# A change to a kernel

A Trainium2 kernel in raw Bass. Each change is traced through the code before it is run; then its result is given, and at the end why.

## The inputs

From the reference program:

~~~python
kernel_name = 'mk_macaron_d1_jaxref_r2_6da5e8'
~~~

The reference program's inputs, by name, type and shape:

~~~text
L0_attn_x: float32 [8, 1024, 512]
L0_attn_Wq: float32 [512, 512]
L0_attn_bq: float32 [512]
L0_attn_Wk: float32 [512, 512]
L0_attn_bk: float32 [512]
L0_attn_Wv: float32 [512, 512]
L0_attn_bv: float32 [512]
L0_attn_Wo: float32 [512, 512]
L0_attn_bo: float32 [512]
L0_ffn_w_router: float32 [512, 32]
L0_ffn_w_gate: float32 [32, 512, 512]
L0_ffn_w_up: float32 [32, 512, 512]
L0_ffn_w_down: float32 [32, 512, 512]
~~~

## The kernel

This version passes the check below. Parts that the changes do not touch are left out, as marked.

~~~python
import concourse.bass as bass
from concourse import mybir
from contextlib import ExitStack
F32 = mybir.dt.float32
F32R = mybir.dt.float32r
BF16 = mybir.dt.bfloat16
I32 = mybir.dt.int32
U32 = mybir.dt.uint32
ALU = mybir.AluOpType
ACT = mybir.ActivationFunctionType
AX = mybir.AxisListType
P = 128
B, L, D = 8, 1024, 512
T = B * L
NH, HD = 16, 32
E, F = 32, 512
# ... lines 17 to 20 left out
KD = D // P
KF = F // P
TJ = 4
GROUP = TJ * P
NG = T // GROUP
# ... lines 26 to 28 left out
BANK = 512
def past(count):
    return max(count, 0) if isinstance(count, int) else count
# ... lines 32 to 48 left out
    def pair(i, more=True):
        body(i, 0, (i, 1), (i + 1, 0) if more else None)
        body(i, 1, (i + 1, 0) if more else None, (i + 1, 1) if more else None)
# ... lines 52 to 56 left out
    def pair(i, left=2):
        rs = [(i + k // 2, k % 2) if k // 2 <= left else None for k in range(6)]
        body(i, 0, rs[0:5])
        body(i, 1, rs[1:6])
# ... lines 61 to 78 left out
class Chain:
    def __init__(self, sem, steps):
        self.sem, self.steps = sem, steps
# ... lines 82 to 89 left out
class Space:
    def __init__(self, nc, name):
        self.nc, self.name, self.ctx, self.sems = nc, name, ExitStack(), []
    def sb(self, name, shape, dt=F32):
        return self.ctx.enter_context(self.nc.sbuf_tensor(f"{self.name}_{name}", shape, dt))
    def ps(self, name, shape, dt=F32):
        return self.ctx.enter_context(self.nc.psum_tensor(f"{self.name}_{name}", shape, dt))
    def bank(self, name, n):
        return self.ps(name, [P, BANK])[:, 0:n]
    def sem(self, name):
        self.sems.append(self.ctx.enter_context(self.nc.semaphore(f"{self.name}_{name}")))
        return self.sems[-1]
    def pair(self, make, name, *a):
        return [make(f"{name}_{i}", *a) for i in range(2)]
# ... lines 104 to 107 left out
            if b != a + 1:
                self.nc.vector.sem_clear(range(lo, a + 1))
                lo = b
        self.nc.all_engine_barrier(sem_only=True)
# ... lines 112 to 117 stand in the diff
    return nc.tensor.matmul(out, lhs[1], rhs[0], start=False, stop=stop)
def tiles(ap):
    return ap.rearrange("(j p) n -> p j n", p=P)
def route(nc, name, moved, x_in, wr, cst, base_out, table, attn=None):
    S = Space(nc, name)
    sb, ps, sem = S.sb, S.ps, S.sem
    NX = 5 if attn else 6
    NA = 3
    with S.ctx:
        ident = sb("ident", [P, P])
# ... lines 128 to 163 left out
        seen = sb("seen", [P, E])
        slot_i = S.pair(sb, "slot_i", [P, TR], I32)
        pay = S.pair(sb, "pay", [P, TR, META], I32)
        tp = S.pair(ps, "tp", [P, KD, P])
        logits = S.bank("logits", TR * E).rearrange("p (j e) -> p j e", e=E)
        posp = S.bank("posp", TR * E).rearrange("p (j e) -> p j e", e=E)
        s_const = sem("s_const")
        s_memset = sem("s_memset")
# ... lines 172 to 201 left out
        if attn:
            ao_in, woT, bo = attn
            bo_sb = sb("bo", [P, D])
            wraw = sb("wraw", [P, KD, D])
            wo = S.pair(sb, "wo", [P, KD, D], F32R)
            ao = [S.pair(sb, f"ao{b}", [P, KD, GROUP], F32R) for b in range(NA)]
# ... lines 208 to 222 left out
        def _(sp):
            def load(r):
                sp.wait_ge(s_tp, past((TJ + 1) * (r - NX + 1) - 1))
                sp.wait_ge(s_base, past(TJ * (r - NX + 1)))
                sp.dma_start(x[r % NX][:, :, :], x_ap(x_in, r)).then_inc(s_x[r % NX], 16)
# ... lines 228 to 286 left out
        def _(act):
# ... lines 288 to 306 left out
            def bases(r, js):
                act.wait_ge(s_lin, 2 * (r + 1))
                act.wait_ge(s_base_stored[r % 2], 16 * (r // 2))
                for j in js:
                    nc.scalar.activation(base[r % 2][:, j, :], x[r % NX][:, j, :], ACT.Identity,
                                         bias=shift[r % 2][:, j:j + 1],
# ... lines 313 to 353 left out
        def _(dve):
# ... lines 355 to 362 left out
            def bias(r):
# ... lines 364 to 423 left out
            def gates(w):
# ... lines 425 to 428 left out
                pick.link(nc.vector.tensor_reduce(out=seen[:, :], in_=onehot[:, :, :].rearrange("p j e -> p e j"),
                                                  axis=AX.X, op=ALU.add))
# ... lines 431 to 509 left out
        def _(pe):
            if attn:
                pe.wait_ge(s_wo, 2)
            def project(r, j):
                n = TJ * r + j
                pe.wait_ge(s_ao[r % NA], 16 * 2 * (r // NA + 1))
                pe.wait_ge(s_x2, past(n - TJ + 1))
                for k in range(KD):
                    last = matmul3(nc, op[j][:, :], [a[:, k, j * P:(j + 1) * P] for a in ao[r % NA]],
                                   [w[:, k, :] for w in wo], k == 0, k == KD - 1)
                last.then_inc(s_op, 1)
            def turn(r, j):
# ... lines 522 to 527 left out
                for k in range(KD):
                    last = nc.tensor.transpose(tp[u % 2][:, k, :], x[r % NX][:, j, k * P:(k + 1) * P], ident[:, :])
                last.then_inc(s_tp, 1)
            def products(r):
# ... lines 532 to 534 left out
                for k in range(KD):
                    for j in range(TJ):
                        last = nc.tensor.matmul(tp[u % 2][j * E:(j + 1) * E, 0, :], wc[:, k, :], xnT[r % 2][j][:, k, :],
# ... lines 538 to 563 left out
            for k in range(KD):
                last = nc.tensor.matmul(posp[:, 0, :], mean_of[:, :], wr_sb[:, k, :], start=k == 0, stop=k == KD - 1)
# ... lines 566 to 602 left out
def experts(nc, name, moved, rows, table, wg, wu, wd, cst):
    S = Space(nc, name)
    sb, ps, sem = S.sb, S.ps, S.sem
    DEPTH = 4
    FULL = C // P
    REST = C - FULL * P
    HALF = D // 2
# ... lines 610 to 612 left out
    with S.ctx:
        ident = sb("ident", [P, P])
# ... lines 615 to 625 left out
        tp = ps("tp", [P, 2, BANK])
# ... lines 627 to 629 left out
        s_const = sem("s_const")
        s_side = sem("s_side")
        s_blank = sem("s_blank")
# ... lines 633 to 757 left out
        def _(act):
# ... lines 759 to 764 left out
            def step(i, b, left):
                e = number(i, b)
                nxt = ahead(i, b, 1)
# ... lines 768 to 785 left out
        def _(dve):
# ... lines 787 to 810 left out
            def step(i, b, left):
                e = number(i, b)
                nxt = ahead(i, b, 1)
                for f in range(KF):
                    n = KF * e + f
                    dve.wait_ge(s_sg, n + 1)
                    dve.wait_ge(s_al, past(n - 1))
# ... lines 818 to 848 left out
        def _(pe):
            pe.wait_ge(s_const, 16)
            def turn(i, b, m):
# ... lines 852 to 859 left out
                nc.tensor.transpose(tp[:, 0, FULL * P:(FULL + 1) * P],
                                    xn[:, FULL * D + m * P:FULL * D + (m + 1) * P], ident[:, :]).then_inc(s_tp, 1)
            def gate_up(i, b):
                e, par = number(i, b), b % 2
                for f in range(KF):
                    n = KF * e + f
                    pe.wait_ge(s_af, past(n - 1))
                    for w, out in ((0, gp), (1, up)):
                        if f == 0:
                            pe.wait_ge(s_lo, 3 * e + w + 1)
                        for m in range(KH):
                            if f == 0 and w == 0:
                                pe.wait_ge(s_xl, KD * e + 2 * m + 2)
                            for h in range(2):
                                k = KH * h + m
                                last = matmul3(nc, out[f % 2][:, :],
# ... lines 876 to 878 left out
                    last.then_inc(s_gu, 1)
            def down(i, b, c):
# ... lines 881 to 884 left out
                pe.wait_ge(s_yc, past(n - 1))
                for f in range(KF):
                    if c == 0:
                        pe.wait_ge(s_al, KF * e + f + 1)
                    last = matmul3(nc, yp[c % 2][:, :],
                                   [a[:, f, c * P:(c + 1) * P] for a in aT],
                                   [s[:, f, :] for s in split[2][par]], f == 0, f == KF - 1)
                last.then_inc(s_y, 1)
            def down_rest(i, b):
# ... lines 894 to 896 left out
                for f in range(KF):
                    for h in range(2):
                        last = nc.tensor.matmul(yp[FULL % 2][h * REST:(h + 1) * REST, 0:HALF],
                                                af[:, f, FULL * P:C], raw[2][par][:, f, h * HALF:(h + 1) * HALF],
                                                start=f == 0, stop=f == KF - 1)
                last.then_inc(s_y, 1)
            def step(i, b, left):
                nxt = ahead(i, b, 1)
# ... lines 905 to 907 left out
                if left:
                    turn(*nxt, 1)
                down(i, b, 1)
                down_rest(i, b)
                if left:
                    gate_up(*nxt)
            for m in range(KH):
# ... lines 915 to 934 stand in the diff
        xa = sb("xa", [P, TJ, D])
        stats = S.pair(sb, "stats", [P, 6])
        mv = sb("mv", [P, TJ, 2])
# ... lines 938 to 953 stand in the diff
        s_wh = sem("s_wh")
        s_w = sem("s_w")
        s_memset = sem("s_memset")
# ... lines 957 to 966 left out
        s_mul = sem("s_mul")
        s_rot = sem("s_rot")
        s_qh = sem("s_qh")
        s_ql = sem("s_ql")
        s_q_stored = [sem(f"s_q_stored{t}") for t in range(NB)]
# ... lines 972 to 980 stand in the diff
        @block.sync
        def _(sp):
            def load(i, par):
                sp.wait_ge(s_xa, past(TJ * (2 * i + par - 1)))
                sp.dma_start(x[par][:, :, :], rows(x_in, i, par)).then_inc(s_x[par], 16)
            def store_q(i, par, t):
                sp.wait_ge(s_ql, NQ * (2 * i + par) + t + 1)
                out = (q_out, k_out)[t // KD]
                g, side = t % KD // 2, t % 2
                for part, s in ((0, qh), (1, ql)):
                    rows_of = out[part, bass.ds(i, 1), g * 2 * P:(g + 1) * 2 * P, par * GROUP:(par + 1) * GROUP].rearrange(
                        "o (h e d) q -> e (o h) d q", e=2, d=HALF)
                    sp.dma_start(rows_of[side], s[t % NB][:, :].bitcast(F32)).then_inc(s_q_stored[t % NB], 16)
            def store_v(i, par, j):
                sp.wait_ge(s_v, TJ * (2 * i + par) + j + 1)
                sp.dma_start(v_out[bass.ds(i, 1), :, par * GROUP + j * P:par * GROUP + (j + 1) * P, :].rearrange(
                    "o g t c -> t (o g) c"), v[j][:, :, :].rearrange("p (g h) c -> p g (h c)", h=2)).then_inc(
                        s_v_stored[j], 16)
            load(0, 0)
            sp.dma_start(ident[:, :], cst["ident"]).then_inc(s_ident, 16)
            for m in ORDER:
                sp.dma_start(wraw[m][:, :, :], wT[m].rearrange("(k p) n -> p k n", p=P)).then_inc(s_wraw[m], 16)
            for m in range(2):
                sp.dma_start(bqk[m][:, :], bias[m]).then_inc(s_const, 16)
            for dst, src in ((cos, cst["cos"]), (sin, cst["sin"])):
# ... lines 1006 to 1014 stand in the diff
                        store_q(i, par, 2 * u - 1)
                    store_v(i, par, u)
                store_q(i, par, NQ - 2)
                store_q(i, par, NQ - 1)
            rounds_ahead(sp, NG, step)
            sp.wait_ge(s_const, 16 * N_CONST)
            for t in range(NB):
# ... lines 1022 to 1027 stand in the diff
            def turn(i, par, u):
                n = NU * (2 * i + par) + u
                pool.wait_ge(s_mul, 4 * n + 3)
                nc.gpsimd.tensor_tensor(out=ac[u % 2][:, :], in0=ac[u % 2][:, :], in1=bs[u % 2][:, :],
                                        op=ALU.subtract).then_inc(s_rot, 1)
                pool.wait_ge(s_mul, 4 * n + 4)
                nc.gpsimd.tensor_tensor(out=bc[u % 2][:, :], in0=bc[u % 2][:, :], in1=as_[u % 2][:, :],
                                        op=ALU.add).then_inc(s_rot, 1)
            def lo_q(i, par, t):
                r = 2 * i + par
                q = (ac, bc)[t % 2][t // 2 % 2]
                pool.wait_ge(s_qh, NQ * r + t + 1)
                pool.wait_ge(s_q_stored[t % NB], 32 * (NQ // NB * r + t // NB))
# ... lines 1041 to 1046 stand in the diff
                    lo_q(i, par, 2 * u + 1)
            rounds_ahead(pool, NG, step)
        @block.scalar
        def _(act):
            act.wait_ge(s_memset, 1)
            def norm(i, par):
                r = 2 * i + par
                act.wait_ge(s_mv, TJ * (r + 1))
                nc.scalar.activation(std[:, :], mv[:, :, 1], ACT.Sqrt, bias=eps[:, 0:1]).then_inc(s_std, 1)
            def hi_w(m):
                act.wait_ge(s_wraw[m], 16)
                nc.scalar.activation(w[m][0][:, :, :], wraw[m][:, :, :], ACT.Copy).then_inc(s_wh, 1)
            def hi_x(i, par, j):
                n = TJ * (2 * i + par) + j
                act.wait_ge(s_tp, n + 1)
                act.wait_ge(s_vp, past(TJ * (2 * i + par - 1)))
                nc.scalar.activation(xT[par][0][:, :, j * P:(j + 1) * P], tp[j % 2][:, :, :],
                                     ACT.Copy).then_inc(s_xh, 1)
            def hi_q(i, par, t):
                r = 2 * i + par
                q = (ac, bc)[t % 2][t // 2 % 2]
                act.wait_ge(s_rot, NQ * r + t + 1)
                act.wait_ge(s_q_stored[t % NB], 32 * (NQ // NB * r + t // NB))
                nc.scalar.activation(qh[t % NB][:, :], q[:, :], ACT.Copy).then_inc(s_qh, 1)
            def step(i, par, nxt, far):
                for u in range(NU):
                    if nxt and u == 1:
                        norm(*nxt)
                    if nxt and u >= 2:
                        hi_x(*nxt, 2 * u - 4)
                        hi_x(*nxt, 2 * u - 3)
                    hi_q(i, par, 2 * u)
                    hi_q(i, par, 2 * u + 1)
            norm(0, 0)
            hi_w(ORDER[0])
            for j in range(TJ):
                hi_x(0, 0, j)
# ... lines 1084 to 1089 stand in the diff
            dve.wait_ge(s_memset, 1)
            def lo_w(m):
                dve.wait_ge(s_wh, ORDER.index(m) + 1)
                nc.vector.tensor_tensor(out=w[m][1][:, :, :], in0=wraw[m][:, :, :], in1=w[m][0][:, :, :].bitcast(F32),
                                        op=ALU.subtract).then_inc(s_w, 1)
            def measure(i, par, js):
                r = 2 * i + par
                dve.wait_ge(s_x[par], 16 * (i + 1))
                for j in js:
                    dve.wait_ge(s_mv, past(TJ * r + j - 1))
# ... lines 1100 to 1123 left out
            def multiply(i, par, t):
                n = NQ * (2 * i + par) + t
                u = t // 2
                pos = slice(par * GROUP, (par + 1) * GROUP)
                dve.wait_ge(s_pp, n + 1)
                if t % 2 == 0:
                    dve.wait_ge(s_ql, past(n - 2))
                for out, table in ((ac, cos), (as_, sin)) if t % 2 == 0 else ((bs, sin), (bc, cos)):
                    nc.vector.scalar_tensor_tensor(out[u % 2][:, :], pp[t % NB][:, :],
                                                   bqk[t // KD][:, t % KD:t % KD + 1], table[:, pos],
                                                   ALU.add, ALU.mult).then_inc(s_mul, 1)
            def copy_v(i, par, j):
                n = TJ * (2 * i + par) + j
                dve.wait_ge(s_vp, n + 1)
                dve.wait_ge(s_v_stored[j], 16 * (2 * i + par))
# ... lines 1139 to 1145 stand in the diff
                        measure(*nxt, (2, 3))
                    if nxt and u >= 2:
                        lo_x(*nxt, 2 * u - 4)
                    multiply(i, par, 2 * u + 1)
                    if nxt and u == 1:
                        normalise(*nxt)
                    if nxt and u >= 2:
# ... lines 1153 to 1161 left out
                lo_x(0, 0, j)
            for m in ORDER[1:]:
                lo_w(m)
# ... lines 1165 to 1170 stand in the diff
            def turn(i, par, j):
                n = TJ * (2 * i + par) + j
                pe.wait_ge(s_xa, n + 1)
                pe.wait_ge(s_xl, past(n - 1))
# ... lines 1175 to 1181 stand in the diff
                if isinstance(n, int) and n in (0, KD):
                    pe.wait_ge(s_w, ORDER.index(m) + 1)
# ... lines 1184 to 1190 stand in the diff
                if isinstance(n, int) and n == 0:
                    pe.wait_ge(s_w, ORDER.index(2) + 1)
                for k in range(KD):
                    last = matmul3(nc, vp[j % 2][:, :], [s[:, k, j * P:(j + 1) * P] for s in xT[par]],
                                   [s[:, k, :] for s in w[2]], k == 0, k == KD - 1)
                last.then_inc(s_vp, 1)
            def step(i, par, nxt, far):
                r = 2 * i + par
# ... lines 1199 to 1212 stand in the diff
    KT = L // P
    HALF = L // 2
    SCALE = 1.0 / float(HD) ** 0.5
    NB = 3
    DEPTH = 3
    NA = KT
    NZ = KT // 2
    ZT = 2 * L // P
    TURN = 1
# ... lines 1222 to 1228 stand in the diff
    ROW_AT = 17
    COPY_O, COPY_Z, HIGH = 5, 16, 31
# ... lines 1231 to 1244 stand in the diff
        ol = S.pair(sb, "ol", [P, HALF], F32R)
        z = S.pair(sb, "z", [P, HALF])
        zt = S.pair(sb, "zt", [P, ZT])
        zi = S.pair(sb, "zi", [P, HALF])
        rest_of = ps("st", [P, 2, 2, HALF])
        st = [rest_of[:, 0, 0, :], rest_of[:, 0, 1, :], rest_of[:, 1, 0, :]]
        oz = rest_of[:, 1, 1, :]
        mx = ps("mx", [P, 2, 2, HALF])
        s_const = sem("s_const")
        s_memset = sem("s_memset")
        s_rin = [sem(f"s_rin{b}") for b in range(DEPTH)]
        s_in = [sem(f"s_in{b}") for b in range(DEPTH)]
        s_mx = sem("s_mx")
        s_max = sem("s_max")
        s_rowq = sem("s_rowq")
# ... lines 1260 to 1262 left out
        s_v = sem("s_v")
# ... lines 1264 to 1277 left out
        N_RIN = 4
        N_IN = 3 + 3 + 1
        ROW_N = AHEAD + ROW_AT - 1
        def tile(h, c):
            return slice((2 * h + c) * HD, (2 * h + c + 1) * HD)
# ... lines 1283 to 1304 stand in the diff
                    sp.wait_ge(s_st, turn(p - DEPTH, 4 * KT - 1) + 1)
                src = (bass.ds(p * (2 * HD), 2 * HD), slice(None))
                for blk, part in enumerate((0, 0, 1)):
                    sp.dma_start(qst[b][blk * HD:(blk + 1) * HD, :, :].bitcast(F32),
                                 q_in[part, src[0], :].rearrange("(h d) q -> d h q", h=2)).then_inc(s_in[b], 16)
                for blk, part in enumerate((0, 1, 0)):
                    sp.dma_start(kst[b][blk * HD:(blk + 1) * HD, :, :].bitcast(F32),
                                 k_in[part, src[0], :].rearrange("(h d) q -> d h q", h=2)).then_inc(s_in[b], 16)
                sp.wait_ge(s_v, past(KT * (p - DEPTH + 1)))
                sp.dma_start(v[b][:, :, :, :].rearrange("p t h c -> p t (h c)"), v_in[bass.ds(p, 1), :, :].rearrange(
                    "o (t p) c -> p (o t) c", p=P)).then_inc(s_in[b], 16)
            def pair_rows(ap, p):
                return ap[2 * p:2 * p + 2, :]
            def give_sums(p):
                sp.wait_ge(s_zo, p + 1)
                for h in range(2):
                    for c in range(2):
                        sp.dma_start(sums[2 * p + h:2 * p + h + 1, half(c)],
                                     z[p % 2][(2 * h + c) * HD:(2 * h + c) * HD + 1, :]).then_inc(s_z_stored, 16)
# ... lines 1324 to 1326 left out
            def take_inverse(p):
# ... lines 1328 to 1331 left out
                sp.wait_ge(s_on, past(p - 1))
                for h in range(2):
                    for c in range(2):
                        sp.dma_start(zi[p % 2][tile(h, c), :], inverse[2 * p + h:2 * p + h + 1, half(c)].broadcast_to(
                            [HD, HALF])).then_inc(s_zi, 16)
            def store(p):
                sp.wait_ge(s_ol, p + 1)
                for part, src in enumerate((oh, ol)):
                    for h in range(2):
# ... lines 1341 to 1353 stand in the diff
                if p + 2 < NP:
                    load(p + 2)
                if 0 < p <= NP - LATE:
# ... lines 1357 to 1360 left out
            for p in range(NP - LATE, NP):
                store(p)
            for par in range(2):
                sp.wait_ge(s_o_stored[par], 16 * N_OUT * (NP // 2))
# ... lines 1365 to 1374 stand in the diff
                if p > 0:
                    pool.wait_ge(s_z, NZ * (p - 1) + g + 1)
                nc.gpsimd.tensor_tensor(out=pairsum[h][g][:, :], in0=pr[h][2 * g][:, :],
                                        in1=pr[h][2 * g + 1][:, :], op=ALU.add).then_inc(s_add, 1)
            def scale(p):
                pool.wait_ge(s_o, p + 1)
                if p < NP - LATE:
# ... lines 1382 to 1402 left out
        def _(act):
            def exps(p, kt, x):
                h, c = x // 2, x % 2
                if c == 0 and p > 0:
                    act.wait_ge(s_v, KT * (p - 1) + kt + 1)
                    act.wait_ge(s_add, NA * (p - 1) + kt // 2 * 2 + h + 1)
                u = turn(p, 4 * kt + x)
                act.wait_ge(s_st, u + 1)
                nc.scalar.activation(pr[h][kt][:, half(c)], st[u % NB], ACT.Exp,
                                     scale=SCALE).then_inc(s_exp, 1)
# ... lines 1413 to 1422 stand in the diff
                act.wait_ge(s_v, KT * (p + 1))
                act.wait_ge(s_ol, past(p - 1))
                nc.scalar.activation(o[p % 2][:, :], oz[:, :], ACT.Copy).then_inc(s_o, 1)
            def copy_z(p):
                act.wait_ge(s_z, NZ * (p + 1))
                act.wait_ge(s_z_stored, past(16 * 4 * (p - 1)))
                nc.scalar.activation(z[p % 2][:, :], oz[:, :], ACT.Copy).then_inc(s_zo, 1)
            def high(p):
# ... lines 1431 to 1440 stand in the diff
                    if p > 0 and n == COPY_O:
                        copy_o(p - 1)
                    if p > 0 and n == COPY_Z:
# ... lines 1444 to 1446 left out
                    if p + 1 < NP and n == ROW_N:
                        copy_row(p + 1)
            copy_o(NP - 1)
            copy_z(NP - 1)
            for p in (NP - 2, NP - 1):
                high(p)
# ... lines 1453 to 1463 stand in the diff
                    dve.wait_ge(s_zt, 16 * (p + 1))
                    nc.vector.reciprocal(zt[p % 2][:, :], zt[p % 2][:, :]).then_inc(s_inv, 1)
                else:
# ... lines 1467 to 1503 stand in the diff
            def scores(p, n):
# ... lines 1505 to 1512 stand in the diff
            def products(p, kt):
                pe.wait_ge(s_exp, turn(p, 4 * kt + 3) + 1)
                if kt == 0:
                    pe.wait_ge(s_zo, p)
                for h in range(2):
                    for c in range(2):
                        last = nc.tensor.matmul(oz[tile(h, c), :], v[p % DEPTH][:, kt, h, :], pr[h][kt][:, half(c)],
                                                start=kt == 0, stop=kt == KT - 1)
                last.then_inc(s_v, 1)
            def totals(p, g):
# ... lines 1523 to 1525 left out
                for h in range(2):
                    for c in range(2):
                        last = nc.tensor.matmul(oz[tile(h, c), :], ones[:, :], pairsum[h][g][:, half(c)],
                                                start=g == 0, stop=g == NZ - 1)
                last.then_inc(s_z, 1)
            def columns(p, j):
                if j < OLD and p > 0:
                    products(p - 1, KT - OLD + j)
                if OLD <= j < OLD + NZ and p > 0:
# ... lines 1535 to 1546 stand in the diff
                for n in range(4 * KT + 1):
# ... lines 1548 to 1558 stand in the diff
                            columns(p, j)
                    if n == ROW_AT and p + 1 < NP:
                        row(p + 1)
                    if n < 4 * KT and AHEAD + n < 4 * KT:
                        scores(p, AHEAD + n)
                    elif n < 4 * KT and p + 1 < NP:
                        scores(p + 1, AHEAD + n - 4 * KT)
            for j in range(OLD + NZ):
                columns(NP, j)
def macaron(nc, x, wq, bq, wk, bk, wv, bv, wo, bo, w_router, w_gate, w_up, w_down,
            c_ident, c_tri, c_iota, c_tok, c_cos, c_sin, out):
    cst = {"ident": c_ident, "tri": c_tri, "iota": c_iota, "tok": c_tok, "cos": c_cos, "sin": c_sin}
    def dram(name, shape, dt=F32):
        return nc.dram_tensor(name, shape, dt, kind="Internal").ap()
    table = [dram(f"table{n}", [NOSLOT, META], I32) for n in range(2)]
    x1 = dram("x1", [T, D])
    q = dram("q", [2, B, D, L])
    k = dram("k", [2, B, D, L])
    v = dram("v", [B, NH // 2, L, 2 * HD])
    ao = dram("ao", [2, B, D, L])
    sums = dram("sums", [B * NH, L])
    inverse = dram("inverse", [B * NH, L])
    moved = {n: [nc.alloc_semaphore(name=f"{n}_moved_{k}") for k in range(many)]
# ... lines 1582 to 1590 stand in the diff
    inv = (np.float32(1.0) / np.float32(10000.0) ** (np.arange(0, HD, 2, dtype=np.float32) / np.float32(HD))).astype(np.float32)
    angle = np.arange(L, dtype=np.float32)[None, :] * np.tile(inv, 2 * P // HD)[:, None]
    t = np.arange(P)
# ... lines 1594 to 1616 left out
        "wq": sided("L0_attn_Wq"), "bq": by_tile("L0_attn_bq"),
        "wk": sided("L0_attn_Wk"), "bk": by_tile("L0_attn_bk"),
# ... lines 1619 to 1631 left out
~~~

## The check

Each version is built for the chip and then run in the instruction-level simulator with its race detector on. The run must end, and the outputs must be finite and agree with the reference within bounds. A version can fail by a data race, a semaphore race, a deadlock, NaN or inf, wrong values, a read of memory that it has not written, or a refusal by the build. The simulator fills memory that was never written with NaN and refuses most reads of bytes that still belong to an earlier tile.

## Change 1, to the kernel above

~~~diff
--- before.py
+++ after.py
@@ -112,6 +112,24 @@
     def block(self):
         self.ctx.callback(self.clear)
         return self.ctx.enter_context(self.nc.Block(no_gpsimd_drain=True))
+class Kept:
+    def __init__(self, nc):
+        self.nc, self.ctx = nc, ExitStack()
+    def tile(self, name, shape, dt=F32):
+        return self.ctx.enter_context(self.nc.sbuf_tensor(f"kept_{name}", shape, dt))
+    def __enter__(self):
+        self.tiles = [self.tile(f"w{m}", [P, KD * D], F32R) for m in range(3)]
+        a, b, c = self.tiles
+        h = BANK
+        self.q = a[:, :].rearrange("p (h q) -> p h q", h=2)
+        self.k = b[:, :].rearrange("p (h q) -> p h q", h=2)
+        self.mq = [c[:, 0:2 * h], self.tile("mq1", [P, L], F32R)]
+        self.mk = [c[:, 2 * h:3 * h], self.tile("mk1", [P, h], F32R)]
+        self.v = c[:, 3 * h:4 * h].rearrange("p (t h c) -> p t h c", t=L // P, h=2).bitcast(F32)
+        self.big = [self.tile(f"big{n}", [P, 2, L // P]) for n in range(2)]
+        return self
+    def __exit__(self, *a):
+        return self.ctx.__exit__(*a)
 def matmul3(nc, out, lhs, rhs, start, stop):
     nc.tensor.matmul(out, lhs[0], rhs[0], start=start, stop=False)
     nc.tensor.matmul(out, lhs[0], rhs[1], start=False, stop=False)
@@ -915,20 +933,26 @@
                 turn(0, 0, m)
             gate_up(0, 0)
             rounds_out(DEPTH, E, step)
-def qkv(nc, name, x_in, wT, bias, cst, q_out, k_out, v_out):
+def qkv(nc, name, x_in, wT, bias, cst, q_out, k_out, v_out, kept):
     S = Space(nc, name)
     sb, ps, sem = S.sb, S.ps, S.sem
     NB = 4
     NQ = 2 * KD
     NU = NQ // 2
     HALF = HD // 2
+    KT = L // P
+    LAST = NG // 2 - 1
     with S.ctx:
         ident = sb("ident", [P, P])
         eps = sb("eps", [P, 1])
         cos = sb("cos", [P, L])
         sin = sb("sin", [P, L])
         w = [S.pair(sb, f"w{m}", [P, KD, D], F32R) for m in range(3)]
-        wraw = [sb(f"wraw{m}", [P, KD, D]) for m in range(3)]
+        area = [sb(f"area{m}", [P, 4, GROUP]) for m in range(3)]
+        wraw = area
+        mq, mk, qst, kst, v0 = kept.mq, kept.mk, kept.q, kept.k, kept.v
+        big = kept.big
+        rowst = sb("rowst", [2 * KT, P], F32R)
         bqk = [sb(f"b{m}", [P, KD]) for m in range(2)]
         bv = sb("bv", [P, D])
         x = S.pair(sb, "x", [P, TJ, D])
@@ -938,16 +962,15 @@
         std = sb("std", [P, TJ])
         rstd = sb("rstd", [P, TJ])
         xT = [S.pair(sb, f"xT{par}", [P, KD, GROUP], F32R) for par in range(2)]
-        ac = S.pair(sb, "ac", [P, GROUP])
-        as_ = S.pair(sb, "as", [P, GROUP])
-        bc = S.pair(sb, "bc", [P, GROUP])
-        bs = S.pair(sb, "bs", [P, GROUP])
+        ac, as_, bc, bs = [[area[m][:, n + h, :] for n in range(2)] for m in range(2) for h in (0, 2)]
         qh = [sb(f"qh{t}", [P, GROUP], F32R) for t in range(NB)]
         ql = [sb(f"ql{t}", [P, GROUP], F32R) for t in range(NB)]
-        v = [sb(f"v{j}", [P, NH, HD]) for j in range(TJ)]
-        tp = S.pair(ps, "tp", [P, KD, P])
-        pp = [ps(f"pp{t}", [P, GROUP]) for t in range(NB)]
-        vp = S.pair(ps, "vp", [P, D])
+        v = [area[2][:, j, :].rearrange("p (h d) -> p h d", h=NH) for j in range(TJ)]
+        tpvp = ps("tpvp", [P, 4, BANK])
+        pps = ps("pps", [P, NB, GROUP])
+        tp = [tpvp[:, j, :].rearrange("p (k t) -> p k t", k=KD) for j in range(2)]
+        vp = [tpvp[:, 2 + j, :] for j in range(2)]
+        pp = [pps[:, t, :] for t in range(NB)]
         s_ident = sem("s_ident")
         s_const = sem("s_const")
         s_wraw = [sem(f"s_wraw{m}") for m in range(3)]
@@ -972,9 +995,18 @@
         s_vp = sem("s_vp")
         s_v = sem("s_v")
         s_v_stored = [sem(f"s_v_stored{j}") for j in range(TJ)]
+        s_rin = sem("s_rin")
+        s_in = sem("s_in")
+        s_blank = sem("s_blank")
+        s_mx = sem("s_mx")
+        s_max = sem("s_max")
+        s_row = sem("s_row")
+        s_rowst = sem("s_rowst")
+        s_rowq = sem("s_rowq")
         block = S.block()
         met = (s_ident, 16)
         N_CONST = 5
+        N_RIN, N_IN = 8, 3 + 3 + 1
         ORDER = (0, 2, 1)
         def rows(ap, i, par):
             return tiles(ap[bass.ds((2 * i + par) * GROUP, GROUP), :])
@@ -1006,9 +1038,30 @@
                 sp.dma_start(dst[:, :], src).then_inc(s_const, 16)
             sp.dma_start(bv[:, :], bias[2].rearrange("(o n) -> o n", o=1).broadcast_to([P, D])).then_inc(s_const, 16)
             load(0, 1)
+            def first_pairs():
+                for t in range(NB):
+                    sp.wait_ge(s_q_stored[t], 32 * 2 * NQ // NB)
+                for p in range(2):
+                    for c in range(2):
+                        sp.dma_start(mq[p][2 * c * HD:2 * (c + 1) * HD, :].bitcast(F32),
+                                     q_out[0, 0, p * (2 * HD):(p + 1) * (2 * HD), :]).then_inc(s_rin, 16)
+                        sp.dma_start(mk[p][2 * c * HD:2 * (c + 1) * HD, :].bitcast(F32),
+                                     k_out[0, 0, p * (2 * HD):(p + 1) * (2 * HD), c * BANK:(c + 1) * BANK]).then_inc(s_rin, 16)
+                for blk, part in enumerate((0, 0, 1)):
+                    sp.dma_start(qst[blk * HD:(blk + 1) * HD, :, :].bitcast(F32),
+                                 q_out[part, 0, 0:2 * HD, :].rearrange("(h d) q -> d h q", h=2)).then_inc(s_in, 16)
+                for blk, part in enumerate((0, 1, 0)):
+                    sp.dma_start(kst[blk * HD:(blk + 1) * HD, :, :].bitcast(F32),
+                                 k_out[part, 0, 0:2 * HD, :].rearrange("(h d) q -> d h q", h=2)).then_inc(s_in, 16)
+                for j in range(TJ):
+                    sp.wait_ge(s_v_stored[j], 16 * 2)
+                sp.dma_start(v0[:, :, :, :].rearrange("p t h c -> p t (h c)"), v_out[0:1, 0, :, :].rearrange(
+                    "o (t p) c -> p (o t) c", p=P)).then_inc(s_in, 16)
             def step(i, par, nxt, far):
                 if far:
                     load(*far)
+                if isinstance(i, int) and (i, par) == (LAST, 0):
+                    first_pairs()
                 for u in range(NU):
                     if u > 0:
                         store_q(i, par, 2 * u - 2)
@@ -1022,6 +1075,8 @@
                 sp.wait_ge(s_q_stored[t], 32 * NG * NQ // NB)
             for j in range(TJ):
                 sp.wait_ge(s_v_stored[j], 16 * NG)
+            sp.wait_ge(s_in, 16 * N_IN)
+            sp.wait_ge(s_rowq, 16)
         @block.gpsimd
         def _(pool):
             nc.gpsimd.memset(eps[:, :], EPS).then_inc(s_memset, 1)
@@ -1041,6 +1096,12 @@
                 nc.gpsimd.tensor_tensor(out=ql[t % NB][:, :], in0=q[:, :], in1=qh[t % NB][:, :].bitcast(F32),
                                         op=ALU.subtract).then_inc(s_ql, 1)
             def step(i, par, nxt, far):
+                if isinstance(i, int) and (i, par) == (LAST, 0):
+                    pool.wait_ge(s_ql, NQ * 2 * LAST)
+                    nc.gpsimd.memset(kst[3 * HD:4 * HD, :, :].bitcast(F32), -1.0).then_inc(s_blank, 1)
+                    pool.wait_ge(s_blank, 1)
+                    nc.gpsimd.memset(qst[3 * HD:4 * HD, :, :].bitcast(F32), 0.0).then_inc(s_blank, 1)
+                    pool.wait_ge(s_blank, 2)
                 for u in range(NU):
                     turn(i, par, u)
                     lo_q(i, par, 2 * u)
@@ -1084,6 +1145,13 @@
             for m in ORDER[1:]:
                 hi_w(m)
             rounds_ahead(act, NG, step)
+            act.wait_ge(s_row, 1)
+            nc.scalar.activation(rowst[:, :], tpvp[0:2 * KT, 0, 0:P], ACT.Copy).then_inc(s_rowst, 1)
+            act.wait_ge(s_rowst, 1)
+            act.wait_ge(s_blank, 2)
+            act.wait_ge(s_in, 16 * N_IN)
+            nc.scalar.dma_start(qst[3 * HD:3 * HD + 1, :, :].bitcast(F32),
+                                rowst[:, :].bitcast(F32)).then_inc(s_rowq, 16)
         @block.vector
         def _(dve):
             dve.wait_ge(s_ident, 16)
@@ -1139,7 +1207,25 @@
                 nc.vector.tensor_tensor(out=v[j][:, :, :],
                                         in0=vp[j % 2][:, :].rearrange("p (h d) -> p h d", h=NH),
                                         in1=bv[:, :].rearrange("p (h d) -> p h d", h=NH), op=ALU.add).then_inc(s_v, 1)
+            def first_max(g):
+                dve.wait_ge(s_mx, g + 1)
+                nc.vector.tensor_reduce(out=big[0][:, g % 2, g // 2:g // 2 + 1],
+                                        in_=tpvp[:, 0:2, :].rearrange("p c k -> p (c k)"),
+                                        axis=AX.X, op=ALU.max).then_inc(s_max, 1)
+            def second_max(qt):
+                dve.wait_ge(s_mx, 2 * KT + qt + 1)
+                src = (pps, tpvp)[qt % 2]
+                nc.vector.tensor_reduce(out=big[1][:, :, qt], in_=src[:, :, :].rearrange("p (h c) k -> p h (c k)", h=2),
+                                        axis=AX.X, op=ALU.max).then_inc(s_max, 1)
             def step(i, par, nxt, far):
+                if not nxt:
+                    for u in range(NU):
+                        for t in (2 * u, 2 * u + 1):
+                            first_max(2 * t)
+                            multiply(i, par, t)
+                            first_max(2 * t + 1)
+                        copy_v(i, par, u)
+                    return
                 for u in range(NU):
                     multiply(i, par, 2 * u)
                     if nxt and u == 0:
@@ -1165,6 +1251,8 @@
             measure(0, 1, (0, 1))
             dve.wait_ge(s_const, 16 * N_CONST)
             rounds_ahead(dve, NG, step)
+            for qt in range(KT):
+                second_max(qt)
         @block.tensor
         def _(pe):
             pe.wait_ge(s_ident, 16)
@@ -1175,7 +1263,35 @@
                 for k in range(KD):
                     last = nc.tensor.transpose(tp[j % 2][:, k, :], xa[:, j, k * P:(k + 1) * P], ident[:, :])
                 last.then_inc(s_tp, 1)
-            def project(i, par, t):
+            def first_rough(g):
+                qt, h = g // 2, g % 2
+                if g == 0:
+                    pe.wait_ge(s_rin, 16 * N_RIN)
+                pe.wait_ge(s_max, g)
+                for c in range(2):
+                    rows = slice((2 * c + h) * HD, (2 * c + h + 1) * HD)
+                    last = nc.tensor.matmul(tpvp[:, c, :], mq[0][rows, qt * P:(qt + 1) * P], mk[0][rows, :],
+                                            start=True, stop=True)
+                last.then_inc(s_mx, 1)
+            def second_rough(qt):
+                dst = (pps, tpvp)[qt % 2]
+                pe.wait_ge(s_max, 2 * KT + past(qt - 1))
+                if qt == 0:
+                    pe.wait_ge(s_mul, 2 * NQ * NG)
+                if qt == 1:
+                    pe.wait_ge(s_v, TJ * NG)
+                    pe.wait_ge(s_rowst, 1)
+                for c in range(2):
+                    for h in range(2):
+                        rows = slice((2 * c + h) * HD, (2 * c + h + 1) * HD)
+                        last = nc.tensor.matmul(dst[:, 2 * h + c, :], mq[1][rows, qt * P:(qt + 1) * P], mk[1][rows, :],
+                                                start=True, stop=True)
+                last.then_inc(s_mx, 1)
+            def row():
+                pe.wait_ge(s_max, 2 * KT)
+                nc.tensor.matmul(tpvp[0:2 * KT, 0, 0:P], big[0][:, :, :].rearrange("p h t -> p (h t)"), ident[:, :],
+                                 start=True, stop=True).then_inc(s_row, 1)
+            def project(i, par, t, more=None):
                 n = NQ * (2 * i + par) + t
                 pe.wait_ge(s_mul, past(2 * (n - NB + 1)))
                 m, c = t // KD, t % KD
@@ -1184,7 +1300,11 @@
                 for k in range(KD):
                     last = matmul3(nc, pp[t % NB][:, :], [s[:, k, c * P:(c + 1) * P] for s in w[m]],
                                    [s[:, k, :] for s in xT[par]], k == 0, k == KD - 1)
+                    if more and k == KD // 2 - 1:
+                        more(2 * t)
                 last.then_inc(s_pp, 1)
+                if more:
+                    more(2 * t + 1)
             def values(i, par, j):
                 n = TJ * (2 * i + par) + j
                 pe.wait_ge(s_v, past(n - 1))
@@ -1199,14 +1319,17 @@
                 pe.wait_ge(s_xl, TJ * (r + 1))
                 for u in range(NU):
                     for t in (2 * u, 2 * u + 1):
-                        project(i, par, t)
+                        project(i, par, t, None if nxt else first_rough)
                         if nxt and t >= KD:
                             turn(*nxt, t - KD)
                     values(i, par, u)
             for j in range(TJ):
                 turn(0, 0, j)
             rounds_ahead(pe, NG, step)
-def attention(nc, name, q_in, k_in, v_in, cst, ao_out, sums, inverse):
+            row()
+            for qt in range(KT):
+                second_rough(qt)
+def attention(nc, name, q_in, k_in, v_in, cst, ao_out, sums, inverse, kept):
     S = Space(nc, name)
     sb, ps, sem = S.sb, S.ps, S.sem
     NP = B * NH // 2
@@ -1222,7 +1345,6 @@
     FIRST = KT - TURN
     AHEAD = 3
     LATE = 2
-    LEAD = 4
     OLD = 2
     ROUGH_AT = (0, 3, 9, 11, 17, 18, 24, 26)
     COLUMNS_AT = (0.5, 3, 6, 9.5, 11, 14, 17.5, 18, 21, 24.5, 24.5, 29)
@@ -1231,14 +1353,14 @@
     with S.ctx:
         ident = sb("ident", [P, P])
         ones = sb("ones", [P, HD])
-        mq = [sb(f"mq{b}", [P, L], F32R) for b in range(DEPTH)]
-        mk = [sb(f"mk{b}", [P, HALF], F32R) for b in range(DEPTH)]
-        qst = [sb(f"q{b}", [P, 2, L], F32R) for b in range(DEPTH)]
-        kst = [sb(f"k{b}", [P, 2, L], F32R) for b in range(DEPTH)]
-        v = [sb(f"v{b}", [P, KT, 2, HD]) for b in range(DEPTH)]
+        mq = kept.mq + [sb("mq2", [P, L], F32R)]
+        mk = kept.mk + [sb("mk2", [P, HALF], F32R)]
+        qst = [kept.q] + [sb(f"q{b}", [P, 2, L], F32R) for b in range(1, DEPTH)]
+        kst = [kept.k] + [sb(f"k{b}", [P, 2, L], F32R) for b in range(1, DEPTH)]
+        v = [kept.v] + [sb(f"v{b}", [P, KT, 2, HD]) for b in range(1, DEPTH)]
         pr = [[sb(f"p{h}_{t}", [P, L]) for t in range(KT)] for h in range(2)]
         pairsum = [[sb(f"pairsum{h}_{t}", [P, L]) for t in range(NZ)] for h in range(2)]
-        big = S.pair(sb, "big", [P, 2, KT])
+        big = kept.big
         rowst = S.pair(sb, "rowst", [2 * KT, P], F32R)
         o = S.pair(sb, "o", [P, HALF])
         oh = S.pair(sb, "oh", [P, HALF], F32R)
@@ -1283,22 +1405,21 @@
         def half(c):
             return slice(c * HALF, (c + 1) * HALF)
         def row_turn(p):
-            return (4 * KT + 1) * (p - 1) + ROW_N + 2 if p else 0
+            return (4 * KT + 1) * (p - 1) + ROW_N + 1
         def turn(p, n):
-            return (4 * KT + 1) * p + n + 1 + (1 if n > ROW_N and p < NP - 1 else 0)
-        def rough_place(p, qt):
-            return rest_of if p == 0 and qt % 2 == 1 else mx
+            return (4 * KT + 1) * p + n + (1 if n > ROW_N and p < NP - 1 else 0)
+        def loads_of(p, have):
+            return p // DEPTH + (0 if p % DEPTH < have else 1)
         @block.sync
         def _(sp):
             def load_max(p):
                 b = p % DEPTH
-                sp.wait_ge(s_mx, past(KT * (p - DEPTH + 1)))
+                sp.wait_ge(s_mx, past(KT * (p - DEPTH - 1)))
                 for c in range(2):
                     sp.dma_start(mq[b][2 * c * HD:2 * (c + 1) * HD, :].bitcast(F32),
                                  q_in[0, p * (2 * HD):(p + 1) * (2 * HD), :]).then_inc(s_rin[b], 16)
-                    if p > 0:
-                        sp.dma_start(mk[b][2 * c * HD:2 * (c + 1) * HD, :].bitcast(F32),
-                                     k_in[0, p * (2 * HD):(p + 1) * (2 * HD), half(c)]).then_inc(s_rin[b], 16)
+                    sp.dma_start(mk[b][2 * c * HD:2 * (c + 1) * HD, :].bitcast(F32),
+                                 k_in[0, p * (2 * HD):(p + 1) * (2 * HD), half(c)]).then_inc(s_rin[b], 16)
             def load(p):
                 b = p % DEPTH
                 if p >= DEPTH:
@@ -1341,13 +1462,9 @@
                         for c in range(2):
                             sp.dma_start(ao_out[part, p * (2 * HD) + h * HD:p * (2 * HD) + (h + 1) * HD, half(c)],
                                          src[p % 2][tile(h, c), :].bitcast(F32)).then_inc(s_o_stored[p % 2], 16)
-            load_max(0)
+            load_max(2)
+            load(1)
             sp.dma_start(ident[:, :], cst["ident"]).then_inc(s_const, 16)
-            load_max(1)
-            load(0)
-            load_max(2)
-            sp.wait_ge(s_rowq, 16)
-            load(1)
             for p in range(NP):
                 if p + 3 < NP:
                     load_max(p + 3)
@@ -1365,10 +1482,10 @@
         @block.gpsimd
         def _(pool):
             nc.gpsimd.memset(ones[:, :], 1.0).then_inc(s_memset, 1)
-            for b in range(DEPTH):
-                pool.wait_ge(s_memset, 1 + 2 * b)
+            for b in range(1, DEPTH):
+                pool.wait_ge(s_memset, 2 * b - 1)
                 nc.gpsimd.memset(kst[b][3 * HD:4 * HD, :, :].bitcast(F32), -1.0).then_inc(s_memset, 1)
-                pool.wait_ge(s_memset, 2 + 2 * b)
+                pool.wait_ge(s_memset, 2 * b)
                 nc.gpsimd.memset(qst[b][3 * HD:4 * HD, :, :].bitcast(F32), 0.0).then_inc(s_memset, 1)
             def add(p, g, h):
                 pool.wait_ge(s_exp, turn(p, 4 * (2 * g + 1) + 2 * h + 1) + 1)
@@ -1413,10 +1530,10 @@
             def copy_row(p):
                 u = row_turn(p)
                 act.wait_ge(s_st, u + 1)
-                act.wait_ge(s_rowq, past(16 * (p - 1)))
+                act.wait_ge(s_rowq, past(16 * (p - 2)))
                 nc.scalar.activation(rowst[p % 2][:, :], st[u % NB][0:2 * KT, 0:P], ACT.Copy).then_inc(s_exp, 1)
                 act.wait_ge(s_exp, u + 1)
-                act.wait_ge(s_memset, 1 + 2 * DEPTH)
+                act.wait_ge(s_memset, 2 * DEPTH - 1)
                 nc.scalar.dma_start(qst[p % DEPTH][3 * HD:3 * HD + 1, :, :].bitcast(F32),
                                     rowst[p % 2][:, :].bitcast(F32)).then_inc(s_rowq, 16)
             def copy_o(p):
@@ -1431,10 +1548,6 @@
                 act.wait_ge(s_on, p + 1)
                 act.wait_ge(s_o_stored[p % 2], 16 * N_OUT * (p // 2))
                 nc.scalar.activation(oh[p % 2][:, :], o[p % 2][:, :], ACT.Copy).then_inc(s_oh, 1)
-            for c in range(2):
-                nc.scalar.dma_start(mk[0][2 * c * HD:2 * (c + 1) * HD, :].bitcast(F32),
-                                    k_in[0, 0:2 * HD, half(c)]).then_inc(s_rin[0], 16)
-            copy_row(0)
             for p in range(NP):
                 for n in range(4 * KT):
                     exps(p, n // 4, n % 4)
@@ -1453,11 +1566,10 @@
         @block.vector
         def _(dve):
             def maxima(p, qt):
-                dve.wait_ge(s_mx, KT * p + qt + 1)
-                if qt == 0 and p > 1:
+                dve.wait_ge(s_mx, KT * (p - 2) + qt + 1)
+                if qt == 0 and p > 2:
                     dve.wait_ge(s_st, row_turn(p - 2) + 1)
-                src = rough_place(p, qt)
-                nc.vector.tensor_reduce(out=big[p % 2][:, :, qt], in_=src[:, :, :, :].rearrange("p h c k -> p h (c k)"),
+                nc.vector.tensor_reduce(out=big[p % 2][:, :, qt], in_=mx[:, :, :, :].rearrange("p h c k -> p h (c k)"),
                                         axis=AX.X, op=ALU.max).then_inc(s_max, 1)
             def invert(p):
                 if p < NP - LATE:
@@ -1467,37 +1579,33 @@
                     dve.wait_ge(s_zo, p + 1)
                     dve.wait_ge(s_on, p - 1)
                     nc.vector.reciprocal(zi[p % 2][:, :], z[p % 2][:, :]).then_inc(s_inv, 1)
-            for qt in range(KT):
-                maxima(0, qt)
-            for r in range(2 * KT - TURN):
-                maxima(1 + r // KT, r % KT)
-            for p in range(1, NP):
+            for p in range(NP):
                 for k in range(KT):
-                    if k < TURN and p + 1 < NP:
+                    if k < TURN and 0 < p < NP - 1:
                         maxima(p + 1, FIRST + k)
                     if k >= TURN and p + 2 < NP:
                         maxima(p + 2, k - TURN)
-                    if k == KT - 2:
+                    if k == KT - 2 and p > 0:
                         invert(p - 1)
             invert(NP - 1)
         @block.tensor
         def _(pe):
-            pe.wait_ge(s_const, 16)
             def rough(p, qt):
                 b = p % DEPTH
                 if qt == 0:
-                    pe.wait_ge(s_rin[b], 16 * N_RIN * (p // DEPTH + 1))
-                pe.wait_ge(s_max, past(KT * p + qt - (1 if p == 0 else 0)))
-                out = rough_place(p, qt)
+                    pe.wait_ge(s_rin[b], 16 * N_RIN * loads_of(p, 2))
+                pe.wait_ge(s_max, KT * (p - 2) + qt)
                 for c in range(2):
                     for h in range(2):
                         rows = slice((2 * c + h) * HD, (2 * c + h + 1) * HD)
-                        last = nc.tensor.matmul(out[:, h, c, :], mq[b][rows, qt * P:(qt + 1) * P], mk[b][rows, :],
+                        last = nc.tensor.matmul(mx[:, h, c, :], mq[b][rows, qt * P:(qt + 1) * P], mk[b][rows, :],
                                                 start=True, stop=True)
                 last.then_inc(s_mx, 1)
             def row(p):
                 u = row_turn(p)
-                pe.wait_ge(s_max, KT * (p + 1))
+                if p == 1:
+                    pe.wait_ge(s_const, 16)
+                pe.wait_ge(s_max, past(KT * (p - 1)))
                 pe.wait_ge(s_exp, past(u - NB + 1))
                 nc.tensor.matmul(st[u % NB][0:2 * KT, 0:P], big[p % 2][:, :, :].rearrange("p h t -> p (h t)"), ident[:, :],
                                  start=True, stop=True).then_inc(s_st, 1)
@@ -1505,8 +1613,10 @@
                 b, u = p % DEPTH, turn(p, n)
                 kt, h, c = n // 4, n // 2 % 2, n % 2
                 if n == 0:
-                    pe.wait_ge(s_in[b], 16 * N_IN * (p // DEPTH + 1))
-                    pe.wait_ge(s_rowq, 16 * (p + 1))
+                    if p == 1:
+                        pe.wait_ge(s_memset, 2 * DEPTH - 1)
+                    pe.wait_ge(s_in[b], 16 * N_IN * loads_of(p, 1))
+                    pe.wait_ge(s_rowq, 16 * p)
                 pe.wait_ge(s_exp, past(u - NB + 1))
                 nc.tensor.matmul(st[u % NB], kst[b][:, h, kt * P:(kt + 1) * P],
                                  qst[b][:, h, half(c)], start=True, stop=True).then_inc(s_st, 1)
@@ -1535,12 +1645,6 @@
                     totals(p - 1, j - OLD)
                 if j >= OLD + NZ and p < NP:
                     products(p, j - OLD - NZ)
-            for qt in range(KT):
-                rough(0, qt)
-            row(0)
-            for qt in range(LEAD):
-                rough(1, qt)
-            pe.wait_ge(s_memset, 1 + 2 * DEPTH)
             for n in range(AHEAD):
                 scores(0, n)
             for p in range(NP):
@@ -1548,11 +1652,9 @@
                     for j in range(KT + NZ):
                         if COLUMNS_AT[j] == n:
                             columns(p, j)
-                    if p == 0 and n % 3 == 0 and LEAD + n // 3 < 2 * KT - TURN:
-                        rough(1 + (LEAD + n // 3) // KT, (LEAD + n // 3) % KT)
                     if n in ROUGH_AT and ROUGH_AT.index(n) < TURN and 0 < p < NP - 1:
                         rough(p + 1, FIRST + ROUGH_AT.index(n))
-                    if n in ROUGH_AT and ROUGH_AT.index(n) >= TURN and 0 < p < NP - 2:
+                    if n in ROUGH_AT and ROUGH_AT.index(n) >= TURN and p + 2 < NP:
                         rough(p + 2, ROUGH_AT.index(n) - TURN)
                     for j in range(KT + NZ):
                         if COLUMNS_AT[j] == n + 0.5:
@@ -1582,9 +1684,10 @@
              for n, many in (("r1", 2), ("e1", 8), ("r2", 2), ("e2", 8))}
     route(nc, "r1", moved["r1"], x, w_router, cst, x1, table[0])
     experts(nc, "e1", moved["e1"], x1, table[0], w_gate, w_up, w_down, cst)
-    qkv(nc, "qkv", x1, (wq, wk, wv), (bq, bk, bv), cst, q, k, v)
-    attention(nc, "att", q.rearrange("s b d q -> s (b d) q"), k.rearrange("s b d q -> s (b d) q"),
-              v.rearrange("b g t c -> (b g) t c"), cst, ao.rearrange("s b d q -> s (b d) q"), sums, inverse)
+    with Kept(nc) as kept:
+        qkv(nc, "qkv", x1, (wq, wk, wv), (bq, bk, bv), cst, q, k, v, kept)
+        attention(nc, "att", q.rearrange("s b d q -> s (b d) q"), k.rearrange("s b d q -> s (b d) q"),
+                  v.rearrange("b g t c -> (b g) t c"), cst, ao.rearrange("s b d q -> s (b d) q"), sums, inverse, kept)
     route(nc, "r2", moved["r2"], x1, w_router, cst, out, table[1], attn=(ao, wo, bo))
     experts(nc, "e2", moved["e2"], out, table[1], w_gate, w_up, w_down, cst)
 def constants(np):
~~~

### Trace

1. Hunks in order.
- `Kept`: SBUF tiles for `q`, `k`, `mq`, `mk`, `v`, `big` that outlive `qkv`; tile `c` is split 0:1024, 1024:1536, 1536:2048.
- `qkv` buffers: `wraw = area`; `ac`, `as_` in `area[0]`, `bc`, `bs` in `area[1]`, `v` in `area[2]`; new `rowst`.
- PSUM: `tpvp` (banks 0,1 `tp`; 2,3 `vp`), `pps` (4 banks).
- Eight new semaphores; `N_RIN, N_IN = 8, 7`.
- SP: `first_pairs` at (LAST, 0), final waits.
- Pool: two memsets on partitions 96:128.
- ACT: row copy and DMA.
- DVE: `first_max`, `second_max`.
- PE: `first_rough`, `second_rough`, `row`.
- `attention`: slot 0 from `kept`, prologue removed, counts shifted.
- `macaron`: `with Kept`.

2. Numbers: NG=16, LAST=7, NQ=8, NU=4, KT=8, NB=4. PSUM in `qkv` is 4+4=8 banks. SBUF per partition: `Kept` 24576+4096+2048+128=30848 B. `qkv`: `w` 49152, `area` 24576, `cos`/`sin` 8192, `x` about 16384, `xa` 8192, `xT` 32768, `qh`/`ql` 16384, `bv` 2048, `ident` and `rowst` 1024, about 159 KB. The total is near 190 KB, under 208 KiB. `attention` trades 22 KiB of slot tiles for 30 KiB of `Kept`.

3. Can `ac`, `bc`, `v` overwrite `wraw` while it is still read? `wraw` is read by `hi_w` (ACT) and `lo_w` (DVE). `lo_w(m)` waits `s_wh` and sits on DVE ahead of every `multiply`, but that is only queue order. First write to `area[0]`: `multiply(0,0,0)` waits `s_pp >= 1`, and `project` n=0 waited `s_w >= 1`, which is `lo_w(0)` complete. `area[2]`: `copy_v` waits `s_vp >= 1`, and `values` n=0 waited `s_w >= ORDER.index(2)+1 = 2`. Both close.

4. `area[1]` is different. The comprehension yields ac=(m0,h0), as_=(m0,h2), bc=(m1,h0), bs=(m1,h2). `multiply(0,0,1)` writes `bs[0]`, `bc[0]` into `area[1]` after `dve.wait_ge(s_pp, 2)`. `project` n=1 has seen only `s_w >= 1`; `s_w >= 3` is waited at n=KD=4. `lo_w(1)` reads `wraw[1]` and is the last `lo_w`, since ORDER=(0,2,1). So a DVE write follows a DVE read of the same bytes with no printed wait on `s_w >= 3`. The ACT read is covered, because `lo_w(1)` waited `s_wh >= 3` on the DVE queue. The Trainium skill, PSUM page, states that the VectorE queue is strict FIFO; its VectorE page warns about same-engine read-after-write, and does not say whether write-after-read needs a wait. Between the two stand `measure(0,1,(0,1))` and `multiply(0,0,0)`, so the data survives. The waits inside `measure` are partly left out; a wait there on a DVE increment made after `lo_w(1)` would order the pair. This stays open as a possible race report.

5. Does `first_pairs` read finished DRAM? It waits `s_q_stored[t] >= 32*2*8//4 = 128`. Each round adds 32 twice per slot, 64, so 128 is rounds 0 and 1, batch 0. By round 14 the value is far higher. Could the wait be met by mixed increments? Each later store to a slot follows `hi_q` waiting `32*(2r + t//4)`, so 128 is a settled value. `s_v_stored[j] >= 32` likewise covers rounds 0 and 1. DMA counts: `s_rin` 2·2·2=8, `s_in` 3+3+1=7, matching the constants. Whether `rounds_ahead` passes an int `i` at (7,0) is left out; the helper near line 57 peels by `left`, and the lines that decide are not printed.

6. Memsets: partitions 96:128 of `kst`, `qst`, disjoint from the DMAs into 0:96. The row DMA into partition 96 waits `s_blank >= 2`. `s_ql >= 112` is the pool's own count after round 13, so it is reachable. The same memset form with `.bitcast(F32)` is an SBUF operand, legal for GpSimd.

7. First write to `tp` banks by `first_rough(0)`: the last readers are `hi_x`/`lo_x` for round 15, and the step opens with `pe.wait_ge(s_xl, TJ*(r+1))` = 64. `lo_x` subtracts the high part; its wait on `s_xh` is left out. Ping-pong: `first_rough(g)` waits `s_max >= g`, `first_max(g)` waits `s_mx >= g+1`. PE order for t: rough(2t), `s_pp` increment, rough(2t+1). DVE order: max(2t), multiply(t), max(2t+1). rough(2t+1) needs max(2t), which precedes multiply(t). `values` j waits `s_v >= n-1`, an earlier `copy_v`. No cycle forms.

8. Row tiles: rough g writes bank c from rows (2c+h)·32, so different row tiles hit different banks. Consecutive g reuse banks 0 and 1 only across the `s_max` wait. The interleaved `start=True` clears bits in banks 0,1 of `tpvp` only, not in `pp`, whose group stays open in `pps`. `big[0][:, g%2, g//2]` matches h and qt.

9. `row()` waits `s_max >= 16` and writes bank 0. ACT waits `s_row`, copies, increments `s_rowst`. `second_rough(0)` writes `pps` after `s_mul >= 2·8·16 = 256`, all multiplies. qt=1 writes `tpvp` after `s_max >= 16`, `s_v >= 64`, `s_rowst >= 1`. qt=2 waits 17, meaning `second_max(0)` is done; qt=7 waits 22, meaning `second_max(5)`, the last reader of `tpvp`. Bank `2h+c` matches `"p (h c) k"`. A four-bank reduce equals the existing `mx` form. SP waits `s_in` and `s_rowq`; `s_rin` was waited by PE.

10. `attention` turns: `turn(0,n)=n` up to ROW_N=19, `row_turn(1)=20`, `turn(0,20)=21`, `turn(0,31)=32`, `turn(1,0)=33`, `row_turn(2)=53`. On PE, `row(1)` at n=17 follows `scores(0,19)`, issued at n=16. The numbering is consistent.

11. Roughs begin at pair 2: p=0 issues qt 0..6, p=1 issues qt 7 then pair 3. DVE follows the same order. `rough(2,0)` waits `s_max >= 0`, `s_rin[2] >= 64·loads_of(2,2)` = 64·1; `rough(3,0)` has loads_of=1, `rough(5,0)` 2. `load_max(3)` waits 0 and overwrites `kept.mq[0]`, last read before the phase barrier. `load_max(5)` waits `s_mx >= 8`, all of pair 2. `maxima(2,·)` overwrites `big[0]` with no wait; pair 0's row was taken in `qkv`. `maxima(3,0)` waits `s_st >= 21`, `row(1)`. `row(2)` waits `s_max >= 8`.

12. `scores`: `s_in` loads_of(0,1)=0, (1,1)=1, (3,1)=1, (4,1)=2. `s_rowq >= 16p` counts copies from pair 1. `copy_row(3)` waits 16, the DMA out of `rowst[1]`. Memsets give 1+4=5=`2*DEPTH-1`, waited in `copy_row` and `scores(1,0)`. The removed `sp.wait_ge(s_rowq,16)` only delayed `load(1)` into a fresh buffer. `load(2)` writes partitions 0:96, apart from the memsets. The removed PE memset wait also guarded `ones`: `totals(0,·)` sits at j=2, n=6 of p=1, after `scores(1,0)`, issued at p=0, n=29. `ident` is waited in `row(1)`.

13. No fault certain on every schedule was found. The riskiest new access is the write of `bs[0]`, `bc[0]` into `area[1]` after `lo_w(1)`; DVE's FIFO order keeps the values, and a race report there is the leading alternative. Next is the reuse of `tpvp` banks 0,1, closed by `pe.wait_ge(s_max, g)` and `pe.wait_ge(s_rowst, 1)`. The forecast is a pass, held with moderate confidence.

Verdict before the run: it passes the check (chance of passing: 60 in 100).

### Result

The version failed with a data race.

~~~text
RaceCondition: Serialization hazard (Pool instruction with Q7 core 0 writing SBUF partitions 96-111 then Pool instruction with Q7 core 6 writing SBUF partitions 96-111): the earlier instruction is Pool instruction #565 and engine Pool is only synchronized with Pool instructions through #564 when the current instruction issues; two Q7 cores both reading, or both writing, the same 16 SBUF partitions at the same time can corrupt data and hang the Pool engine (seen on trn2 hardware). Make the Pool engine wait for the earlier instruction's completion before it issues the current one.
Earlier instruction:
I-17403 :  PL Memset wait:S[att_s_memset]>=4 out=[dt.float32@att_q2_set+196608:[[2048, 32], [1, 2048]]] mode=Const constant=0  update:S[att_s_memset]++1
Current instruction:
I-17405 :  PL TensorTensor wait:S[att_s_exp]>=6 out=[dt.float32@att_pairsum0_0_set:[[1024, 128], [1, 1024]]] in=[dt.float32@att_p0_0_set:[[1024, 128], [1, 1024]], dt.float32@att_p0_1_set:[[1024, 128], [1, 1024]]] op=AluOpType.add  update:S[att_s_add]++1
~~~

## Trying a fix

The earlier instruction is the last `qst` memset, `b = 2`. It waits `s_memset >= 4` and raises the count to 5. The current one is `add(0, 0, 0)`, waiting `s_exp >= turn(0, 5) + 1 = 6`. Core 0 of the memset, counted from partition 96, and core 6 of the add share partitions 96-111. Before the change, ACT ran `copy_row(0)`, with its wait for every memset, ahead of all exponentials, so `s_exp` implied the memsets. Removing `copy_row(0)` set the fault off: `copy_row(1)` comes only after step `ROW_N = 19`, and nothing orders memset five before the first add. Pool must itself wait for `2 * DEPTH - 1 = 5` after the loop, covering every later Pool instruction. In `qkv`, `pool.wait_ge(s_blank, 2)` already does this.

~~~diff
--- before.py
+++ after.py
@@ -1488,4 +1488,5 @@
                 pool.wait_ge(s_memset, 2 * b)
                 nc.gpsimd.memset(qst[b][3 * HD:4 * HD, :, :].bitcast(F32), 0.0).then_inc(s_memset, 1)
+            pool.wait_ge(s_memset, 2 * DEPTH - 1)
             def add(p, g, h):
                 pool.wait_ge(s_exp, turn(p, 4 * (2 * g + 1) + 2 * h + 1) + 1)
~~~

The memsets give `1 + 2 * 2 = 5` increments, all from Pool ahead of the new wait, so it can be met and closes the pair in the message. It takes no space and changes no other count. The remaining risk is a second fault later in `attention`, hidden by the early stop. The shifted counts of `s_rowq`, `s_mx`, `s_max` and `s_st` recount consistently, and the message already lies past `qkv`, so a pass is likely. Chance of passing: 88 in 100.

The patched version passed the check.

The run confirms that the wait cures the fault: Pool itself now waits for its last memset. The patched version was not run on a chip. It gives up only overlap between that memset and the first adds. "Removing `copy_row(0)` set the fault off" is half of it: the removed `pe.wait_ge(s_memset, 1 + 2 * DEPTH)` ahead of `scores(0, n)` alone would have protected the adds. A wait restored there is another place to mend, but its count must now be `2 * DEPTH - 1 = 5`: with the two memsets of `b = 0` gone, the old count of 7 is never reached and PE would deadlock.

## Why change 1 failed

The rule comes from the message: two Q7 cores may not both write, or both read, the same 16 partitions at once, even in different tiles. The warning in the Trainium skill, GPSIMD Engine Reference, that consecutive Pool instructions are no barrier covers another case, reads of another core's writes.

Before the change two waits protected the add: PE's ahead of `scores(0, n)` and ACT's in `copy_row(0)`. Either would have been enough, and the change postponed both to pair 1.

The trace in hindsight. Step 12 found the removed wait but listed only data consumers: "The removed PE memset wait also guarded `ones`". It never followed `add`'s `s_exp` wait back through `exps` and `scores(0, n)` to see that it no longer reaches the last memset. The wait lost with `copy_row(0)` went unlisted. Step 13 therefore looked for the greatest risk in the `area[1]` write and the `tpvp` banks, and not at the Pool queue of `attention`.

Step 6 passed over the pointer: the new `qkv` memsets are fenced on Pool itself by `pool.wait_ge(s_ql, NQ * 2 * LAST)` and `pool.wait_ge(s_blank, 2)`. The step called the first merely "reachable", while the `attention` loop had no closing wait.

Step 2's "22 KiB of slot tiles" is wrong: 8+4+8+8+2 = 30 KiB, since `mq` and `mk` take slots 0 and 1 from `kept`, not only the "slot 0" of step 1. Step 5 pointed at the wrong helper: `pair(i, left=2)` calls its body with three arguments, while `step(i, par, nxt, far)` in `qkv` fits the four-argument calls in `pair(i, more=True)`. The `area[1]` write of step 4 stands unchanged in the patched version, which passed, so the checker did not report it; that settles nothing about the chip.

To carry over. When a change removes or postpones a wait on a Pool compute instruction's semaphore, in whichever engine, check each later Pool instruction in which a different Q7 core, counted from the operand's start partition, writes the same 16 partitions that the earlier one writes, or reads the same ones that it reads. If that wait was its only ordering after the earlier instruction, it needs another, even if it touches a different tile.
